# A change to a kernel

A Trainium2 kernel in Tile for eight cores. Each change is traced through the code before it is run; then its result is given, and at the end why.

## The inputs

From the reference program:

~~~python
kernel_name = 'mk_seq_preln_d2_jaxref_r8_3d6d4e'
~~~

The reference program's inputs, by name, type and shape, before any split over the cores:

~~~text
L0_attn_x: bfloat16 [1, 2048, 128]
L0_attn_w_qkv: bfloat16 [384, 128]
L0_attn_w_proj: bfloat16 [128, 128]
L0_attn_q_norm_w: bfloat16 [8]
L0_attn_k_norm_w: bfloat16 [8]
L0_ffn_w_freq_real: bfloat16 [128, 128]
L0_ffn_w_freq_imag: bfloat16 [128, 128]
L0_ffn_bias: bfloat16 [128]
L1_attn_Wq: bfloat16 [128, 128]
L1_attn_bq: bfloat16 [128]
L1_attn_Wk: bfloat16 [128, 128]
L1_attn_bk: bfloat16 [128]
L1_attn_Wv: bfloat16 [128, 128]
L1_attn_bv: bfloat16 [128]
L1_attn_Wo: bfloat16 [128, 128]
L1_attn_bo: bfloat16 [128]
L1_attn_stdp: bfloat16 [16]
L1_ffn_Wq: bfloat16 [128, 2560]
L1_ffn_Wkv: bfloat16 [128, 5120]
L1_ffn_Ws: bfloat16 [128, 40]
L1_ffn_Wd: bfloat16 [128, 40]
L1_ffn_Wo: bfloat16 [64, 640]
~~~

## The kernel

This version passes the check below. Parts that the changes do not touch are left out, as marked.

~~~python
import numpy as np
import ml_dtypes
import concourse.bass as bass
from concourse import mybir
from concourse.ap import AP
F32 = mybir.dt.float32
BF = mybir.dt.bfloat16
F16 = mybir.dt.float16
FR = mybir.dt.float32r
ALU = mybir.AluOpType
ACTF = mybir.ActivationFunctionType
AX = mybir.AxisListType
# ... lines 13 to 18 left out
def input_shard_spec():
    return {
        "L1_ffn_Wq": (None, CORE),
# ... lines 22 to 24 left out
def fast_path(tc, nc, ins, out):
    V, S, G, T, SP = nc.vector, nc.scalar, nc.gpsimd, nc.tensor, nc.sync
    PE_ONLY = {mybir.EngineType.PE}
    S.preload_act_table_set("natural_log_exp_and_others")
    x = ins["L0_attn_x"]
    ident_np = np.eye(128, dtype=np.float32)
# ... lines 31 to 33 left out
    t = np.arange(2048, dtype=np.float32)
    fr = (32.0 ** (-np.arange(0, 8, 2, dtype=np.float32) / 8)).astype(np.float32)
    ang = (t[:, None] * fr[None]).astype(np.float32)
    c_, s_ = np.cos(ang), np.sin(ang)
    cs_np = np.concatenate([c_, c_, s_, s_], 1).astype(np.float32).reshape(16, 128, 16).transpose(1, 0, 2).copy()
# ... lines 39 to 63 left out
    with tc.sbuf_pool(name="cp", bufs=1) as cp, tc.sbuf_pool(name="wk", bufs=2) as wk:
        xs = cp.tile([128, 16, 128], BF, name="xs")
        xv = x[0].rearrange("(t p) d -> p t d", p=128)
        SP.dma_start(out=xs[:, 0:4, :], in_=xv[:, 0:4, :])
        pid = SP.partition_id()
# ... lines 69 to 75 left out
        wq3 = ins["L0_attn_w_qkv"].rearrange("(s r) d -> s r d", s=3)
        qn_, kn_ = ins["L0_attn_q_norm_w"], ins["L0_attn_k_norm_w"]
        S.dma_start(out=cst[:], in_=cst_d[:])
        S.dma_start(out=perm[:], in_=perm_d[:])
        for s in range(3):
            SP.dma_start(out=w3[16 * s:16 * s + 16, :], in_=wq3[s, bass.ds(pid * 16, 16), :])
        SP.dma_start(out=wcol[0:16, :], in_=AP(qn_.tensor, 0, [[0, 2], [1, 8], [1, 1]]))
        SP.dma_start(out=wcol[16:32, :], in_=AP(kn_.tensor, 0, [[0, 2], [1, 8], [1, 1]]))
        S.dma_start(out=xs[:, 4:8, :], in_=xv[:, 4:8, :])
        SP.dma_start(out=cs_sb[:], in_=cs_d[:])
        SP.dma_start(out=qkw[:, 0, :], in_=qn_.partition_broadcast(128))
        SP.dma_start(out=qkw[:, 1, :], in_=kn_.partition_broadcast(128))
        SP.dma_start(out=fold[:], in_=fold_d[:])
        for c in range(2, 4):
            S.dma_start(out=xs[:, 4 * c:4 * c + 4, :], in_=xv[:, 4 * c:4 * c + 4, :])
        dft = cp.tile([128, 768], F32, name="dft")
        SP.dma_start(out=dft[:], in_=dft_d[:])
        sq = {}
        for nm in ["L0_ffn_w_freq_real", "L0_ffn_w_freq_imag", "L0_attn_w_proj", "L1_attn_Wo"]:
            sq[nm] = cp.tile([128, 128], BF, name=nm)
            SP.dma_start(out=sq[nm][:], in_=ins[nm][:, :])
        kvqw = cp.tile([128, 3, 128], BF, name="kvqw")
        for i, nm in enumerate(["L1_attn_Wk", "L1_attn_Wv", "L1_attn_Wq"]):
            SP.dma_start(out=kvqw[:, i, :], in_=ins[nm][:, :])
        bia = cp.tile([128, 5, 128], BF, name="bia")
        for i, nm in enumerate(["L0_ffn_bias", "L1_attn_bk", "L1_attn_bv", "L1_attn_bq", "L1_attn_bo"]):
            SP.dma_start(out=bia[:, i, :], in_=ins[nm].partition_broadcast(128))
        stdb = cp.tile([128, 1], BF, name="stdb")
        std = ins["L1_attn_stdp"]
        SP.dma_start(out=stdb[:], in_=AP(std.tensor, 0, [[1, 16], [0, 8], [1, 1]]))
        xo = cp.tile([128, 2, 128], BF, name="xo")
        SP.dma_start(out=xo[:], in_=x[0][bass.ds(pid * 256, 256), :].rearrange("(a p) d -> p a d", a=2))
        wcf = cp.tile([128, 960], BF, name="wcf")
        SP.dma_start(out=wcf[:, 0:320], in_=ins["L1_ffn_Wkv"][:, bass.ds(pid * 320, 320)])
        SP.dma_start(out=wcf[:, 320:640], in_=ins["L1_ffn_Wq"][:, :])
        SP.dma_start(out=wcf[:, 640:960], in_=ins["L1_ffn_Wkv"][:, bass.ds(pid * 320 + 2560, 320)])
        wgb = cp.tile([128, 80], BF, name="wgb")
        SP.dma_start(out=wgb[:, 0:40], in_=ins["L1_ffn_Wd"][:, :])
        SP.dma_start(out=wgb[:, 40:80], in_=ins["L1_ffn_Ws"][:, :])
        wos = cp.tile([128, 3, 128], BF, name="wos")
        G.memset(wos[:], 0.0)
        wo5 = ins["L1_ffn_Wo"].rearrange("d (e m) -> d e m", e=5)
        SP.dma_start(out=wos[0:64, :, :], in_=wo5[:, 0:5:2, :])
        SP.dma_start(out=wos[64:128, 0:2, :], in_=wo5[:, 1:4:2, :])
        ident = cst[:, 0:128]
        keep = cst[:, 128:256]
        maskq = cst[:, 256:384]
        blkm = dft[:, 256:384]
        identf = dft[:, 384:512]
        QT = cp.tile([128, 2048], F16, name="QT")
        KT = cp.tile([128, 2048], F16, name="KT")
# ... lines 127 to 136 left out
        SP.dma_start(out=KQ[64:128].rearrange("p t a f -> p (t a f)"), in_=zero_d[:])
        G.memset(mc[:], 0.0)
        ident16 = cp.tile([128, 128], F16, name="ident16")[:]
        V.tensor_copy(ident16, ident)
        epsc = cp.tile([128, 3], F32, name="epsc")
        G.memset(epsc[:, 0:1], 1e-5)
        G.memset(epsc[:, 1:2], 1e-6)
        G.memset(epsc[:, 2:3], 1.0)
        wpT = cp.tile([128, 128], F32, name="wpT")
        woT = cp.tile([128, 128], F32, name="woT")
        kvqT = cp.tile([128, 384], F32, name="kvqT")
        Mf = cp.tile([128, 128], F32, name="Mf")
        wg = cp.tile([128, 80], F32, name="wg")
        wgc = cp.tile([128, 80], F32, name="wgc")
        Os = cp.tile([128, 8, 16, 2], F32, name="Os")
        recs = cp.tile([128, 48], F32, name="recs")
        with tc.psum_pool(name="psA", bufs=1) as ps, tc.manual_schedule(engines=PE_ONLY):
            def xtile(dtype=F32):
                return ps.tile([128, 1024 if dtype == F32 else 2048], dtype, name="X", tag="X", bufs=2)
            def misc(dtype=F32):
                turn[0] += 1
                return ps.tile([128, 512 if dtype == F32 else 1024], dtype, name="Z", tag=f"acc{turn[0] % 4}", bufs=1)
# ... lines 159 to 168 left out
            def weights_T():
                pw = misc()
# ... lines 171 to 179 left out
            def prep_x(c):
                pt = xtile(BF)
                for i in range(4):
                    T.transpose(pt[:, i * 128:(i + 1) * 128], xs[:, 4 * c + i, :], ident)
                S.copy(xT[:, c * 512:(c + 1) * 512], pt[:, 0:512])
                st = wk.tile([128, 4, 6], F32, name="st")
                mv = wk.tile([128, 4, 2], F32, name="mv")
                for i in range(4):
                    V.bn_stats(st[:, i, :], xs[:, 4 * c + i, :])
                    V.bn_aggr(mv[:, i, :], st[:, i, :])
                cv = ve[:, 4 * c:4 * c + 4]
                G.tensor_scalar(cv, mv[:, :, 1], 1e-5, None, ALU.add)
            def prep_z(c):
                cv = ve[:, 4 * c:4 * c + 4]
                z = misc()
# ... lines 195 to 200 left out
                S.activation(sqv[:], zv[:, :, 0:32], ACTF.Square)
# ... lines 202 to 204 left out
                G.tensor_scalar(ee[:], cv, 1e-6, None, ALU.mult)
                uu = wk.tile([128, 5, 4], F32, name="uu")
                V.scalar_tensor_tensor(uu[:, 0:4, :], ss[:], 0.125, bc(ee[:].unsqueeze(2), [128, 4, 4]), ALU.mult, ALU.add)
                G.tensor_copy(uu[:, 4, :], cv)
                S.activation(uu[:], uu[:], ACTF.Ln)
                rr = wk.tile([128, 5, 4], F32, name="rr")
                S.activation(rr[:], uu[:], ACTF.Exp, scale=-0.5)
# ... lines 212 to 233 left out
            def prep_t(c):
# ... lines 235 to 238 left out
                cc = slice(c * 512, (c + 1) * 512)
                V.tensor_copy(QT[:, cc], pt2[:, 0:512])
                if c == 0:
                    S.copy(KT[:, cc], pt2[:, 1024:1536])
# ... lines 243 to 251 left out
            def warm(n):
                pw_ = xtile()
                for _ in range(n):
                    T.matmul(pw_[:, 0:384], ident, cst[:, 0:384], start=True, stop=True)
# ... lines 256 to 260 left out
            sg1 = cp.tile([128, 1], F32, name="sg1")
            wr = cp.tile([128, 3, 128], F32, name="wr")
            uv = cp.tile([128, 2, 128], F32, name="uv")
            kvqf = cp.tile([128, 3, 128], F32, name="kvqf")
            kvqm = cp.tile([128, 3], F32, name="kvqm")
            Cc, Sc, C0 = dft[:, 0:128], dft[:, 128:256], dft[:, 512:640]
            def side0():
                G.tensor_copy(wr[:, 0, :], sq["L0_ffn_w_freq_real"][:])
                G.tensor_copy(wr[:, 1, :], sq["L0_ffn_w_freq_imag"][:])
                G.tensor_scalar(wr[:, 2, :], wr[:, 0, :], -1.0, None, ALU.mult)
                G.tensor_copy(wg[:], wgb[:])
                G.tensor_copy(sg1[:], stdb[:])
                S.activation(sg1[:], sg1[:], ACTF.Exp, scale=-1.0)
                G.tensor_scalar(sg1[:], sg1[:], 1.0, None, ALU.add)
                V.reciprocal(sg1[:], sg1[:])
# ... lines 276 to 281 stand in the diff
                    T.matmul(pm0[:, h * 512:h * 512 + 128], QT[64 * h:64 * h + 64, 0:128], KT[64 * h:64 * h + 64, 0:128], start=True, stop=True)
                for h in range(2):
                    T.matmul(pm0[:, h * 512:h * 512 + 128], ident, maskq, start=False, stop=True, skip_group_check=True)
                V.tensor_reduce(mc[:, 32:97:64], pm0[:].rearrange("p (h k) -> p h k", h=2)[:, :, 0:128], AX.X, ALU.max, negate=True)
                pt0 = misc(F16)
                T.transpose(pt0[:, 0:128], mc[:], ident16)
                V.tensor_copy(QT[32:33, 0:128], pt0[32:33, 0:128])
                V.tensor_copy(QT[96:97, 0:128], pt0[96:97, 0:128])
            accs_ = []
            def score(c, grp):
                p = xtile()
                W = 0
                for (j, off, q0, w) in grp:
                    for h in range(2):
                        hs = slice(64 * h, 64 * h + 64)
                        T.matmul(p[:, h * 512 + off:h * 512 + off + w], KT[hs, j * 128:(j + 1) * 128],
                                 QT[hs, c * 512 + q0:c * 512 + q0 + w], start=True, stop=True)
                    if j == 0 and c == 0:
                        for h in range(2):
                            T.matmul(p[:, h * 512:h * 512 + 128], ident, cst[:, 384:512], start=False, stop=True, skip_group_check=True)
                    W = max(W, off + w)
                P = wk.tile([128, 2, 512], FR, name="P", bufs=6)
                S.activation(P[:, :, 0:W], p[:].rearrange("p (h f) -> p h f", h=2)[:, :, 0:W], ACTF.Exp)
                for (j, off, q0, w) in grp:
                    if j >= 4 * c and j > 0:
                        V.scalar_tensor_tensor(P[:, :, off:off + 128], P[:, :, off:off + 128], 3e38,
                                               bc(keep.unsqueeze(1), [128, 2, 128]), ALU.min, ALU.mult)
                return P
            def values(c, grp, P):
                for (j, off, q0, w) in grp:
                    if j == 0:
                        accs_[:] = [ps.tile([128, 512], F32, name="acc", tag=f"acc{2 * (c % 2) + k}", bufs=1) for k in range(2)]
                    for h in range(2):
                        for half in range(2):
                            ks = slice(64 * half, 64 * half + 64)
                            v0 = (2 * j + h) * 128 - 64 * h
                            T.matmul(accs_[half][:, q0:q0 + w], va[ks, v0:v0 + 128], P[ks, h, off:off + w],
                                     start=(j == 0 and h == 0), stop=True, skip_group_check=True)
            def gather_heads(c):
# ... lines 321 to 323 left out
                st = {}
                def part(k):
                    if k == 0:
                        st["po"] = ps.tile([128, 512], F32, name="po", tag=f"acc{2 * (c % 2)}", bufs=1)
                    po = st["po"]
# ... lines 329 to 336 left out
                                            pov[:, a::2, :, 0:8], bc(rv[:, a::2], [128, 2, 2, 8]), ALU.mult)
                return [lambda: part(0), lambda: part(1)]
            seq = []
            for c in range(4):
                gl = [[(j, 0, 0, 512)] for j in range(4 * c + 1)]
                gl.append([(4 * c + 1, 0, 128, 384), (4 * c + 3, 384, 384, 128)])
                gl.append([(4 * c + 2, 0, 256, 256)])
                for k, grp in enumerate(gl):
                    seq.append((c, grp, k == len(gl) - 1))
            hooks = {2: [lambda: prep_t(1)], 5: [lambda: prep_t(2)], 11: [lambda: prep_t(3)]}
            prep_t(0)
            first_rows()
            prep_z(2)
# ... lines 350 to 355 stand in the diff
                if last:
                    f = gather_heads(c)
                    folds.append([3, f[0]])
                    folds.append([4, f[1]])
            for k, (c, grp, last) in enumerate(seq):
                for f in hooks.pop(k, []):
                    f()
                pend.append((c, grp, last, score(c, grp)))
                if len(pend) > 2:
                    retire()
                for f in folds:
                    f[0] -= 1
                while folds and folds[0][0] <= 0:
                    folds.pop(0)[1]()
            while pend:
                retire()
            for f in folds:
                f[1]()
        with tc.psum_pool(name="psR", bufs=1) as ps, tc.manual_schedule(engines=PE_ONLY):
            def atile(dtype=F32):
                return ps.tile([128, 512 if dtype == F32 else 1024], dtype, name="A", tag="A", bufs=6)
            def warm(src, n):
                pw_ = ps.tile([128, 512], F32, name="W", tag="W", bufs=1)
                for _ in range(n):
                    T.matmul(pw_[:, 0:128], identf, src, start=True, stop=True)
            OR0 = cp.tile([128, 8, 32], F32, name="OR0")
# ... lines 382 to 418 stand in the diff
                mv = wk.tile([128, 2, 2], F32, name="lmv")
                rs = wk.tile([128, 2], F32, name="lrs", bufs=4)
                for a in range(2):
                    V.bn_stats(st[:, a, :], src[:, a, :])
                    V.bn_aggr(mv[:, a, :], st[:, a, :])
                S.activation(rs[:], mv[:, :, 1], ACTF.Ln, bias=epsc[:, 0:1])
                S.activation(rs[:], rs[:], ACTF.Exp, scale=-0.5)
                return mv, rs
            def rowsT(src, nm, dst=None):
                pt = atile()
                for a in range(2):
                    T.transpose(pt[:, a * 128:(a + 1) * 128], src[:, a, :], identf)
                xT_ = cp.tile([128, 256], F32, name=nm)
                S.copy(xT_[:], pt[:, 0:256])
# ... lines 433 to 437 left out
            for a in range(2):
                T.transpose(ptO[:, a * 128:(a + 1) * 128], orf[:, a::2], identf)
            oT = cp.tile([128, 256], F32, name="oT")
            S.copy(oT[:], ptO[:, 0:256])
            for a in range(2):
                T.matmul(pav[:, a, :], oT[:, a * 128:(a + 1) * 128], wpT[:], start=True, stop=True)
# ... lines 444 to 452 left out
            for a in range(2):
                T.matmul(pa[:, a * 128:(a + 1) * 128], x1T[:, a * 128:(a + 1) * 128], Mf[:], start=True, stop=True)
# ... lines 455 to 463 left out
            for a in range(2):
                T.matmul(pkv[:, a * 256:(a + 1) * 256], x2T[:, a * 128:(a + 1) * 128], kvqT[:, 0:256], start=True, stop=True)
            pq = atile()
            for a in range(2):
                T.matmul(pq[:, a * 128:(a + 1) * 128], x2T[:, a * 128:(a + 1) * 128], kvqT[:, 256:384], start=True, stop=True)
# ... lines 469 to 474 left out
            S.activation(ke[:], kvu[:, :, 0:128], ACTF.Exp)
# ... lines 476 to 485 left out
            S.copy(kvs[:, 8:9], pkk[:, 128:129])
# ... lines 487 to 495 left out
            S.activation(qe[:], qu[:], ACTF.Exp)
# ... lines 497 to 513 left out
            S.activation(dd[:], pd[:, 0:256], ACTF.Ln, bias=epsc[:, 1:2])
            S.activation(dd[:], dd[:], ACTF.Exp, scale=-1.0)
            aT = cp.tile([128, 256], F32, name="aT")
            V.tensor_tensor(aT[:], pn[:, 0:256], dd[:], ALU.mult)
            pa = atile()
            for a in range(2):
                T.matmul(pa[:, a * 128:(a + 1) * 128], aT[:, a * 128:(a + 1) * 128], woT[:], start=True, stop=True)
            x3 = cp.tile([128, 2, 128], F32, name="x3")
            V.tensor_tensor(x3[:], pa[:, 0:256].rearrange("p (a d) -> p a d", a=2), x2b[:], ALU.add)
            x3T = rowsT(x3, "x3T")
            warm(x3[:, 0, :], 2)
            mv3, r3 = stats(x3)
            xh = cp.tile([128, 2, 128], BF, name="xh")
# ... lines 527 to 532 stand in the diff
            V.tensor_copy(h3b[:], pt[:, 0:256])
            XT = cp.tile([128, 8, 256], BF, name="XT")
            with tc.collective(replica_groups=GROUPS, shared_outs=[XT[:]], sems=1) as cc:
# ... lines 536 to 559 stand in the diff
            md = cp.tile([128, 2, 8, 5], BF, name="md")
            for a in range(2):
                for w, slots in ((0, (5,)), (1, (0, 10))):
                    g0 = a * 16 + w * 8
                    for so in slots:
                        V.scalar_tensor_tensor(gs[:, :, a, so:so + 5], win[:, g0:g0 + 8, :], 2.0, sg[:, g0:g0 + 8, :], ALU.is_ge, ALU.mult)
                G.tensor_scalar(md[:, a], win[:, a * 16:a * 16 + 8, :], 2.0, None, ALU.is_ge)
            GT = cp.tile([128, 8, 30], F32, name="GT")
            with tc.collective(replica_groups=GROUPS, shared_outs=[GT[:]], sems=1) as cc:
# ... lines 569 to 596 stand in the diff
            cnt = {}
            def e1(qc, j, st):
                hf, qq = qc // 2, qc % 2
                p = ps.tile([128, 512], F32, name="X", tag="X", bufs=3)
                tq = 8 * qq + hf
                T.matmul(p[:].rearrange("p (a f) -> p a f", a=4), KQ[:, j, 0, :], KQ[:, tq:tq + 7:2, 1, :], start=True, stop=True)
                st["P"] = wk.tile([128, 512], BF, name="PD", bufs=5)
                S.activation(st["P"][:], p[:], ACTF.Exp, scale=0.125)
            oS = [cp.tile([128, 8, 66], BF, name=f"oS{i}") for i in range(2)]
            G.memset(oS[0][:, :, 64:66], 1.0)
            ok = cp.tile([128, 2, 48], F32, name="ok")
            okm = cp.tile([128, 1], F32, name="okm")
            bad = cp.tile([1, 1], I32, name="bad")
            def e2(qc, j, st):
                hf, qq = qc // 2, qc % 2
                if qc not in accs:
                    accs[qc] = ps.tile([128, 4, 65], F32, name="acc", tag="acc", bufs=2)
# ... lines 614 to 620 stand in the diff
                    rec = recs[:, 32 + 4 * qc:36 + 4 * qc].unsqueeze(2)
                    V.reciprocal(rec, accs[qc][:, :, 64:65])
                    V.tensor_tensor(oS[hf][:, 4 * qq:4 * qq + 4, 0:64], accs[qc][:, :, 0:64], bc(rec, [128, 4, 64]), ALU.mult)
                    if qq == 1:
                        return lambda: owner(hf)
            def owner(hf):
                if hf == 1:
                    V.tensor_scalar(ok[:, 0, :], recs[:], LO_SUM, None, ALU.is_ge)
                    V.scalar_tensor_tensor(ok[:, 1, :], recs[:], HI_SUM, ok[:, 0, :], ALU.is_le, ALU.mult)
                    V.tensor_reduce(okm[:], ok[:, 1, :], AX.X, ALU.min)
                    V.tensor_copy(oS[1][:, :, 64:66], bc(okm[:].unsqueeze(2), [128, 8, 2]))
                OR = cp.tile([128, 8, 66], BF, name=f"OR{hf}")
                with tc.collective(replica_groups=GROUPS, shared_outs=[OR[:]], sems=1) as cc:
# ... lines 634 to 640 left out
                def fin1():
                    pt = misc()
                    for b in range(3):
                        for k, h in enumerate((0, 1, 2, 6, 3, 4, 7, 5)):
                            T.matmul(pt[:, b * 128:(b + 1) * 128], om[:, h, 2 * b:2 * b + 2, :].rearrange("p e d -> p (e d)"), ident, start=(k == 0), stop=(k == 7))
                    omT = cp.tile([128, 3, 128], BF, name=f"omT{hf}")
                    V.tensor_copy(omT[:].rearrange("p b t -> p (b t)"), pt[:, 0:384])
                    def fin2():
                        py = misc()
# ... lines 650 to 658 left out
                        if hf == 1:
                            okr = cp.tile([128, 2], BF, name="okr")
                            V.tensor_reduce(okr[:, 0:1], OR[:, :, 64], AX.X, ALU.min)
                            pb = misc()
# ... lines 663 to 672 left out
            def emit_e():
                qc, j = queue.pop(0)
                st = {}
                e1(qc, j, st)
                clock[0] += 0.48
                pend.append((qc, j, st))
                drain(2)
                while later and later[0][0] <= clock[0]:
                    f = later.pop(0)[1]()
                    if f is not None:
                        later.append((clock[0] + 4.0, f))
            def drain(keep):
                while len(pend) > keep:
                    f = e2(*pend.pop(0))
                    if f is not None:
                        later.append((clock[0] + 1.0, f))
            prep1(0, tiles[0])
            prep1(1, tiles[1])
            for n, tt in enumerate(tiles):
                prep2(n, tt)
                if n + 2 < 16:
                    prep1(n + 2, tiles[n + 2])
                done.append(tt)
                if n == 3:
                    queue += [(0, j) for j in done]
                elif n == 7:
                    queue += [(0, tt)] + [(1, j) for j in done]
                elif n > 7:
                    queue += [(0, tt), (1, tt)]
                elif n > 3:
                    queue += [(0, tt)]
# ... lines 704 to 710 left out
            while later:
                f = later.pop(0)[1]()
                if f is not None:
                    later.append((0, f))
        flag = nc.values_load(bad[0:1, 0:1], min_val=0, max_val=1)
    return flag
def true_max_path(tc, nc, ins, out):
    V, S, G, T, SP = nc.vector, nc.scalar, nc.gpsimd, nc.tensor, nc.sync
    x = ins["L0_attn_x"]
    ident_np = np.eye(128, dtype=ml_dtypes.bfloat16)
# ... lines 721 to 723 left out
    t = np.arange(2048, dtype=np.float32)
    fr = (32.0 ** (-np.arange(0, 8, 2, dtype=np.float32) / 8)).astype(np.float32)
    ang = (t[:, None] * fr[None]).astype(np.float32)
    cs = np.concatenate([np.cos(ang), np.sin(ang)], 1).astype(np.float32)
    cs_np = cs.reshape(16, 128, 8).transpose(1, 0, 2).copy()
# ... lines 729 to 735 left out
    pid = SP.partition_id()
    with tc.sbuf_pool(name="cp", bufs=1) as cp, tc.sbuf_pool(name="wk", bufs=2) as wk, \
            tc.psum_pool(name="ps", bufs=2) as ps:
        def ptile(dtype=F32):
            return ps.tile([128, 1536 if dtype == F32 else 3072], dtype, name="S", tag="S", bufs=2)
        def atile(dtype=F32):
            return ps.tile([128, 512 if dtype == F32 else 1024], dtype, name="A", tag="A", bufs=2)
# ... lines 743 to 746 left out
        SP.dma_start(out=xs[:, 0:4, :], in_=xv[:, 0:4, :])
        S.dma_start(out=cst[:], in_=cst_d[:])
        wq3 = ins["L0_attn_w_qkv"].rearrange("(s r) d -> s r d", s=3)
        for s in range(3):
            SP.dma_start(out=w3[16 * s:16 * s + 16, :], in_=wq3[s, bass.ds(pid * 16, 16), :])
        cs_sb = cp.tile([128, 16, 8], F32, name="cs_sb")
        S.dma_start(out=cs_sb[:], in_=cs_d[:])
        qkw = cp.tile([128, 2, 8], BF, name="qkw")
        S.dma_start(out=qkw[:, 0, :], in_=ins["L0_attn_q_norm_w"].partition_broadcast(128))
        S.dma_start(out=qkw[:, 1, :], in_=ins["L0_attn_k_norm_w"].partition_broadcast(128))
        for c in range(1, 4):
            SP.dma_start(out=xs[:, 4 * c:4 * c + 4, :], in_=xv[:, 4 * c:4 * c + 4, :])
        dft = cp.tile([128, 384], F32, name="dft")
        SP.dma_start(out=dft[:], in_=dft_d[:])
        sq = {}
        for nm in ["L0_attn_w_proj", "L0_ffn_w_freq_real", "L0_ffn_w_freq_imag", "L1_attn_Wq", "L1_attn_Wk", "L1_attn_Wv", "L1_attn_Wo"]:
            sq[nm] = cp.tile([128, 128], BF, name=nm)
            SP.dma_start(out=sq[nm][:], in_=ins[nm][:, :])
        bia = cp.tile([128, 4, 128], BF, name="bia")
        for i, nm in enumerate(["L0_ffn_bias", "L1_attn_bk", "L1_attn_bv", "L1_attn_bo"]):
            SP.dma_start(out=bia[:, i, :], in_=ins[nm].partition_broadcast(128))
        bqs = cp.tile([128, 2], BF, name="bqs")
        SP.dma_start(out=bqs[:, 0:1], in_=ins["L1_attn_bq"].unsqueeze(1))
        std = ins["L1_attn_stdp"]
        SP.dma_start(out=bqs[:, 1:2], in_=AP(std.tensor, 0, [[1, 16], [0, 8], [1, 1]]))
        xo = cp.tile([128, 2, 128], BF, name="xo")
        SP.dma_start(out=xo[:], in_=x[0][bass.ds(pid * 256, 256), :].rearrange("(p a) d -> p a d", a=2))
        wcat = cp.tile([128, 3, 320], BF, name="wcat")
        SP.dma_start(out=wcat[:, 0, :], in_=ins["L1_ffn_Wq"][:, :])
        SP.dma_start(out=wcat[:, 1, :], in_=ins["L1_ffn_Wkv"][:, bass.ds(pid * 320, 320)])
        SP.dma_start(out=wcat[:, 2, :], in_=ins["L1_ffn_Wkv"][:, bass.ds(pid * 320 + 2560, 320)])
        wgb = cp.tile([128, 80], BF, name="wgb")
        SP.dma_start(out=wgb[:, 0:40], in_=ins["L1_ffn_Wd"][:, :])
        SP.dma_start(out=wgb[:, 40:80], in_=ins["L1_ffn_Ws"][:, :])
        wg = cp.tile([128, 80], F32, name="wg")
        G.tensor_copy(wg[:], wgb[:])
        wos = cp.tile([128, 3, 128], BF, name="wos")
        G.memset(wos[:], 0.0)
        wo5 = ins["L1_ffn_Wo"].rearrange("d (e m) -> d e m", e=5)
        SP.dma_start(out=wos[0:64, :, :], in_=wo5[:, 0:5:2, :])
        SP.dma_start(out=wos[64:128, 0:2, :], in_=wo5[:, 1:4:2, :])
        ident = cst[:, 0:128]
        ident16 = cp.tile([128, 128], F16, name="ident16")[:]
        G.tensor_copy(ident16, ident)
        identf = cp.tile([128, 128], F32, name="identf")[:]
        G.tensor_copy(identf, ident)
# ... lines 793 to 804 left out
        def evac_transpose(dst, src, w=128):
            dt = src.dtype
            pt = atile(dt)
            T.transpose(pt[0:dst.shape[0], 0:w], src, (ident16 if dt == F16 else ident)[0:src.shape[0], 0:src.shape[0]])
            V.tensor_copy(dst, pt[0:dst.shape[0], 0:w])
# ... lines 810 to 827 left out
        for qk in range(2):
            for h in range(2):
                g = qk * 2 + h
                for s in range(2):
                    sl = slice(4 * s, 4 * s + 4)
                    so = slice(4 - 4 * s, 8 - 4 * s)
                    G.tensor_tensor(TA[:, :, g, sl], cs_sb[:, :, 0:4], bc(wsc[:, qk:qk + 1, sl], [128, 16, 4]), ALU.mult)
                    wsrc = wng if s == 0 else wsc
                    G.tensor_tensor(TB[:, :, g, sl], cs_sb[:, :, 4:8], bc(wsrc[:, qk:qk + 1, so], [128, 16, 4]), ALU.mult)
# ... lines 837 to 839 left out
        for c in range(4):
            pt = atile(BF)
            for i in range(4):
                T.transpose(pt[:, i * 128:(i + 1) * 128], xs[:, 4 * c + i, :], ident)
            S.copy(xT[:, c * 512:(c + 1) * 512], pt[:, 0:512])
# ... lines 845 to 850 left out
            st = wk.tile([128, 4, 6], F32, name="st")
            mv = wk.tile([128, 4, 2], F32, name="mv")
            for i in range(4):
                V.bn_stats(st[:, i, :], xs[:, 4 * c + i, :])
                V.bn_aggr(mv[:, i, :], st[:, i, :])
            cv = ve[:, 4 * c:4 * c + 4]
            V.tensor_scalar(cv, mv[:, :, 1], 1e-5, None, ALU.add)
            lnv = wk.tile([128, 4], F32, name="lnv")
            S.activation(lnv[:], cv, ACTF.Ln)
            S.activation(rst[:, 4 * c:4 * c + 4], lnv[:], ACTF.Exp, scale=-0.5)
            sqv = wk.tile([128, 4, 32], F32, name="sqv")
            S.activation(sqv[:], zv[:, :, 0:32], ACTF.Square)
# ... lines 863 to 865 left out
            V.tensor_scalar(ee[:], cv, 1e-6, None, ALU.mult)
            uu = wk.tile([128, 4, 4], F32, name="uu")
            V.scalar_tensor_tensor(uu[:], ss[:], 0.125, bc(ee[:].unsqueeze(2), [128, 4, 4]), ALU.mult, ALU.add)
            S.activation(uu[:], uu[:], ACTF.Ln)
            rr = wk.tile([128, 4, 4], F32, name="rr")
            S.activation(rr[:], uu[:], ACTF.Exp, scale=-0.5)
# ... lines 872 to 896 left out
            cc = slice(c * 512, (c + 1) * 512)
            V.tensor_copy(QT[0:64, cc], pt2[0:64, 0:512])
            S.copy(KT[0][0:32, cc], pt2[64:96, 0:512])
            S.copy(KT[1][32:64, cc], pt2[96:128, 0:512])
        wT = {}
        for nm in ["L0_attn_w_proj", "L1_attn_Wq", "L1_attn_Wo"]:
            wT[nm] = cp.tile([128, 128], F32, name="t" + nm)
        wkvT = cp.tile([128, 256], F32, name="wkvT")
        evac_transpose(wT["L0_attn_w_proj"][:], sq["L0_attn_w_proj"][:])
        evac_transpose(wT["L1_attn_Wq"][:], sq["L1_attn_Wq"][:])
        evac_transpose(wkvT[:, 0:128], sq["L1_attn_Wk"][:])
        evac_transpose(wkvT[:, 128:256], sq["L1_attn_Wv"][:])
        sgm = cp.tile([128, 2], F32, name="sgm")
        V.tensor_copy(sgm[:], bqs[:])
        sg1 = cp.tile([128, 1], F32, name="sg1")
        S.activation(sg1[:], sgm[:, 1:2], ACTF.Exp, scale=-1.0)
        V.tensor_scalar(sg1[:], sg1[:], 1.0, None, ALU.add)
        V.reciprocal(sg1[:], sg1[:])
        pto = atile(BF)
        T.transpose(pto[:, 0:128], sq["L1_attn_Wo"][:], ident)
        V.tensor_scalar(wT["L1_attn_Wo"][:], pto[:, 0:128], sg1[:], None, ALU.mult)
        wr = cp.tile([128, 3, 128], F32, name="wr")
        V.tensor_copy(wr[:, 0, :], sq["L0_ffn_w_freq_real"][:])
        V.tensor_copy(wr[:, 1, :], sq["L0_ffn_w_freq_imag"][:])
        V.tensor_scalar(wr[:, 2, :], wr[:, 0, :], -1.0, None, ALU.mult)
        Cc, Sc = dft[:, 0:128], dft[:, 128:256]
        uv = cp.tile([128, 2, 128], F32, name="uv")
        pu = atile()
        T.matmul(pu[:, 0:128], wr[:, 0, :], Cc, start=True, stop=False)
        T.matmul(pu[:, 0:128], wr[:, 1, :], Sc, start=False, stop=True)
        T.matmul(pu[:, 128:256], wr[:, 1, :], Cc, start=True, stop=False)
        T.matmul(pu[:, 128:256], wr[:, 2, :], Sc, start=False, stop=True)
        V.tensor_copy(uv[:, 0, :], pu[:, 0:128])
        V.tensor_scalar(uv[:, 1, :], pu[:, 128:256], -1.0, None, ALU.mult)
        pm = atile()
        T.matmul(pm[:, 0:128], uv[:, 0, :], Cc, start=True, stop=False)
        T.matmul(pm[:, 0:128], uv[:, 1, :], Sc, start=False, stop=True)
        Mf = cp.tile([128, 128], F32, name="Mf")
        V.tensor_scalar(Mf[:], pm[:, 0:128], 1.0 / 128, None, ALU.mult)
        ndA = [cp.tile([128, 16, 128], BF, name=f"ndA{h}") for h in range(2)]
        OT = cp.tile([16, 2048], F32, name="OT")
        def rowmax_diag(nd, nparts, pieces, scr):
# ... lines 939 to 948 left out
            V.tensor_scalar(nd, ident, mm, -1.0, ALU.mult, ALU.mult)
        for c in range(4):
            for h in range(2):
                for qt in range(4 * c, 4 * c + 4):
# ... lines 953 to 955 left out
                    for k0 in range(0, nk, 1536):
                        k1 = min(nk, k0 + 1536)
                        def emit(p, k0=k0, k1=k1, qsl=qsl, h=h, nk=nk):
                            for kk in range(k0, k1, 512):
# ... lines 960 to 962 left out
                                if last:
                                    T.matmul(p[:, ke - 128 - k0:ke - k0], ident, maskq, start=False, stop=True, skip_group_check=True)
                        pieces.append((k1 - k0, emit))
                    rowmax_diag(ndA[h][:, qt, :], len(pieces), pieces, wk)
            banks = []
            for h in range(2):
                for j in range(4 * c):
                    banks.append([(h, j, 0, 4 * c, 512)])
            for h in range(2):
                banks.append([(h, 4 * c, 0, 4 * c, 512)])
                banks.append([(h, 4 * c + 1, 0, 4 * c + 1, 384), (h, 4 * c + 3, 384, 4 * c + 3, 128)])
            banks.append([(0, 4 * c + 2, 0, 4 * c + 2, 256), (1, 4 * c + 2, 256, 4 * c + 2, 256)])
# ... lines 975 to 977 left out
            for g0 in range(0, len(banks), 3):
                grp = banks[g0:g0 + 3]
                p = ptile()
                for b, bank in enumerate(grp):
                    for (h, j, off, qt0, w) in bank:
# ... lines 983 to 986 left out
                        if diag:
                            T.matmul(o[:, 0:128], ident, maskT, start=False, stop=True, skip_group_check=True)
                P = wk.tile([128, 1536], F16, name="P", bufs=3)
                W = 512 * len(grp)
                S.activation(P[:, 0:W], p[:, 0:W], ACTF.Exp)
                for b, bank in enumerate(grp):
                    for (h, j, off, qt0, w) in bank:
                        for a in range(w // 128):
                            po = b * 512 + off + a * 128
                            T.matmul(av[:, h, qt0 + a - 4 * c, 0:17], P[:, po:po + 128], va[:, j, h, 0:17],
# ... lines 997 to 1005 left out
            pt = atile()
            for a in range(4):
                T.transpose(pt[0:16, a * 128:(a + 1) * 128], O[:, a].rearrange("p h d -> p (h d)"), identf)
            V.tensor_copy(OT[:, c * 512:(c + 1) * 512], pt[0:16, 0:512])
# ... lines 1010 to 1013 left out
        def layernorm_T(src, nm):
            st = wk.tile([128, 2, 6], F32, name="lst")
            mv = wk.tile([128, 2, 2], F32, name="lmv")
            for a in range(2):
                V.bn_stats(st[:, a, :], src[:, a, :])
                V.bn_aggr(mv[:, a, :], st[:, a, :])
            rs = wk.tile([128, 2], F32, name="lrs")
            V.tensor_scalar(rs[:], mv[:, :, 1], 1e-5, None, ALU.add)
            S.activation(rs[:], rs[:], ACTF.Ln)
            S.activation(rs[:], rs[:], ACTF.Exp, scale=-0.5)
            xh = wk.tile([128, 2, 128], F32, name="lxh")
            for a in range(2):
                V.tensor_scalar(xh[:, a, :], src[:, a, :], mv[:, a, 0:1], rs[:, a:a + 1], ALU.subtract, ALU.mult)
            pt = atile()
            for a in range(2):
                T.transpose(pt[:, a * 128:(a + 1) * 128], xh[:, a, :], identf)
            xhT = cp.tile([128, 256], F32, name=nm)
            V.tensor_copy(xhT[:], pt[:, 0:256])
            return xhT
        pa = atile()
        for a in range(2):
            T.matmul(pa[:, a * 128:(a + 1) * 128], OTall[:, a::2], wT["L0_attn_w_proj"][:], start=True, stop=True)
# ... lines 1036 to 1041 left out
        for a in range(2):
            T.matmul(pa[:, a * 128:(a + 1) * 128], h1[:, a * 128:(a + 1) * 128], Mf[:], start=True, stop=True)
# ... lines 1044 to 1058 left out
        S.activation(ke[:], ke[:], ACTF.Exp)
# ... lines 1060 to 1067 left out
        blkm = dft[:, 256:384]
# ... lines 1069 to 1079 left out
        S.activation(qe[:], qe[:], ACTF.Exp)
# ... lines 1081 to 1099 left out
        for a in range(2):
            T.matmul(pa[:, a * 128:(a + 1) * 128], aT[:, a * 128:(a + 1) * 128], wT["L1_attn_Wo"][:], start=True, stop=True)
# ... lines 1102 to 1105 left out
        S.copy(h3b[:], h3[:])
# ... lines 1107 to 1111 left out
        pl = atile()
        plv = pl[:, 0:160].rearrange("p (t f) -> p t f", t=2)
        for a in range(2):
            T.matmul(plv[:, a, :], h3[:, a * 128:(a + 1) * 128], wg[:], start=True, stop=True)
        sg = cp.tile([128, 32, 5], F32, name="sg")
        S.activation(sg[:].rearrange("p g e -> p (g e)"), pl[:, 0:160], ACTF.Exp, scale=-1.0)
        V.tensor_scalar(sg[:], sg[:], 1.0, None, ALU.add)
        V.reciprocal(sg[:], sg[:])
        win = cp.tile([128, 32, 5], F32, name="win")
        for e in range(5):
            G.memset(win[:, :, e:e + 1], float(e))
        for d in range(1, 5):
            cmp_ = wk.tile([128, 32, 4], F32, name="cmp")
            cv = cmp_[:, :, 0:5 - d]
            V.tensor_tensor(cv, sg[:, :, 0:5 - d], sg[:, :, d:5], ALU.is_ge)
            V.tensor_tensor(win[:, :, 0:5 - d], win[:, :, 0:5 - d], cv, ALU.add)
            V.tensor_tensor(win[:, :, d:5], win[:, :, d:5], cv, ALU.subtract)
        gs = cp.tile([128, 8, 2, 3, 5], F32, name="gs")
        for a in range(2):
            for w in range(2):
                g0 = a * 16 + w * 8
                if w == 0:
                    V.tensor_scalar(gs[:, :, a, 2, :], win[:, g0:g0 + 8, :], 2.0, None, ALU.is_ge)
                V.scalar_tensor_tensor(gs[:, :, a, w, :], win[:, g0:g0 + 8, :], 2.0, sg[:, g0:g0 + 8, :], ALU.is_ge, ALU.mult)
        GT = cp.tile([128, 8, 30], F32, name="GT")
        with tc.collective(replica_groups=GROUPS, shared_outs=[GT[:]], sems=1) as cc:
            nn = cc.remote_dma_broadcast_einops(GT[:], gs[:].rearrange("p s a g e -> p (s a g e)"), remote_sem=cc.sems[0], rearrange="R p (S f) -> S p R f")
# ... lines 1139 to 1147 left out
        for tt in range(16):
            p = ptile()
            for i in range(3):
                T.matmul(p[:, i * 512:i * 512 + 320], XTf[:, tt * 128:(tt + 1) * 128], wcat[:, i, :], start=True, stop=True)
            G5 = G5s[tt % 2]
            for i in range(3):
                V.tensor_tensor(G5[:, 6 * i:6 * i + 5, :], p[:, i * 512:i * 512 + 320].rearrange("p (e d) -> p e d", e=5),
                                bc(gt[:, tt, (0, 1, 1)[i], :].unsqueeze(2), [128, 5, 64]), ALU.mult)
            o = atile()
            for e in range(6):
                T.matmul(o[:, 0:128], G5[:, 5 + e:7 + e, :].rearrange("p e d -> p (e d)"), ident, start=(e == 0), stop=(e == 5))
            for e in range(3):
                T.matmul(o[:, 128:256], G5[:, 2 * e:2 * e + 2, :].rearrange("p e d -> p (e d)"), ident, start=(e == 0), stop=(e == 2))
            for e in range(5):
                T.matmul(o[:, 256:320], ident, G5[:, 12 + e, :], start=(e == 0), stop=(e == 4))
            S.copy(KD[:, tt * 128:(tt + 1) * 128], o[:, 0:128])
            S.copy(QD[:, tt * 128:(tt + 1) * 128], o[:, 128:256])
# ... lines 1165 to 1170 left out
        for c in range(4):
# ... lines 1172 to 1183 left out
            for g0 in range(0, 16, 3):
# ... lines 1185 to 1190 left out
                P = wk.tile([128, 1536], BF, name="P", bufs=3)
# ... lines 1192 to 1205 left out
            for a in range(4):
                pt = atile(BF)
# ... lines 1208 to 1219 left out
        py = atile()
# ... lines 1221 to 1228 left out
        SP.dma_start(out=out[0].rearrange("(r p a) d -> p r (a d)", r=8, a=2), in_=XF[:])
def kernel(tc, ins, outs):
    nc = tc.nc
    ins = {k: v[:] for k, v in ins.items()}
# ... lines 1233 to 1235 left out
~~~

## The check

Each version is built for the chip and then run in the instruction-level simulator with its race detector on. The run must end, and the outputs must be finite and agree with the reference within bounds. A version can fail by a data race, a semaphore race, a deadlock, NaN or inf, wrong values, a read of memory that it has not written, or a refusal by the build. The simulator fills memory that was never written with NaN and refuses most reads of bytes that still belong to an earlier tile. Tile gives a tile its slot at its first write; tiles of one tag take their slots in the order in which the code first writes them, while other ready work may be reordered; a deadlock over slots is found when the kernel is built.

## Change 1, to the kernel above

~~~diff
--- before.py
+++ after.py
@@ -276,6 +276,38 @@
                 V.tensor_reduce(kvqm[:], kvqw[:], AX.X, ALU.add)
                 G.tensor_scalar(kvqm[:], kvqm[:], 1.0 / 128, None, ALU.mult)
                 G.tensor_tensor(kvqf[:], kvqw[:], bc(kvqm[:].unsqueeze(2), [128, 3, 128]), ALU.subtract)
+            side_tag = ["acc0"]
+            def sidet(dtype=F32):
+                return ps.tile([128, 512 if dtype == F32 else 1024], dtype, name="sd", tag=side_tag[0], bufs=1)
+            def tr_w(dst, src, scale=None):
+                pt = sidet(BF if src.dtype == BF else F32)
+                T.transpose(pt[:, 0:128], src, ident if src.dtype == BF else identf)
+                if scale is None:
+                    V.tensor_copy(dst, pt[:, 0:128])
+                else:
+                    V.tensor_scalar(dst, pt[:, 0:128], scale, None, ALU.mult)
+            def side1():
+                pu = sidet()
+                T.matmul(pu[:, 0:128], wr[:, 0, :], C0, start=True, stop=False)
+                T.matmul(pu[:, 0:128], wr[:, 1, :], Sc, start=False, stop=True)
+                T.matmul(pu[:, 128:256], wr[:, 1, :], C0, start=True, stop=False)
+                T.matmul(pu[:, 128:256], wr[:, 2, :], Sc, start=False, stop=True)
+                V.tensor_copy(uv[:, 0, :], pu[:, 0:128])
+                V.tensor_scalar(uv[:, 1, :], pu[:, 128:256], -1.0, None, ALU.mult)
+            def side2():
+                pm = sidet()
+                T.matmul(pm[:, 0:128], uv[:, 0, :], Cc, start=True, stop=False)
+                T.matmul(pm[:, 0:128], uv[:, 1, :], Sc, start=False, stop=True)
+                V.tensor_scalar(Mf[:], pm[:, 0:128], 1.0 / 128, None, ALU.mult)
+            def side3():
+                pg = sidet()
+                T.matmul(pg[:, 0:80], dft[:, 640:768], wg[:], start=True, stop=True)
+                V.tensor_copy(wgc[:], pg[:, 0:80])
+            sides = [lambda: tr_w(wpT[:], sq["L0_attn_w_proj"][:]), side1, side3, side2,
+                     lambda: tr_w(kvqT[:, 0:128], kvqf[:, 0, :]),
+                     lambda: tr_w(kvqT[:, 128:256], kvqf[:, 1, :]),
+                     lambda: tr_w(kvqT[:, 256:384], kvqf[:, 2, :]),
+                     lambda: tr_w(woT[:], sq["L1_attn_Wo"][:], sg1[:])]
             def first_rows():
                 pm0 = xtile()
                 for h in range(2):
@@ -350,6 +382,8 @@
             prep_z(3)
             side0()
             pend, folds = [], []
+            for k_, f_ in zip((15, 17, 19, 26, 28, 30, 31, 32), sides):
+                hooks.setdefault(k_, []).append(lambda f_=f_, k_=k_: (side_tag.__setitem__(0, "acc3" if k_ < 21 else "acc1"), f_()))
             def retire():
                 c, grp, last, P = pend.pop(0)
                 values(c, grp, P)
@@ -382,37 +416,6 @@
             with tc.collective(replica_groups=GROUPS, shared_outs=[OR0[:]], sems=1) as cc:
                 nn = cc.remote_dma_broadcast_einops(OR0[:], Os[:].rearrange("p s f a -> p (s f a)"), remote_sem=cc.sems[0], rearrange="R p (S f) -> S p R f")
                 cc.wait_inc(cc.sems[0], nn, acquire=[OR0[:]])
-            def tr_w(dst, src, scale=None):
-                pt = atile(BF if src.dtype == BF else F32)
-                T.transpose(pt[:, 0:128], src, ident if src.dtype == BF else identf)
-                if scale is None:
-                    S.copy(dst, pt[:, 0:128])
-                else:
-                    S.activation(dst, pt[:, 0:128], ACTF.Copy, scale=scale)
-            def side1():
-                pu = atile()
-                T.matmul(pu[:, 0:128], wr[:, 0, :], C0, start=True, stop=False)
-                T.matmul(pu[:, 0:128], wr[:, 1, :], Sc, start=False, stop=True)
-                T.matmul(pu[:, 128:256], wr[:, 1, :], C0, start=True, stop=False)
-                T.matmul(pu[:, 128:256], wr[:, 2, :], Sc, start=False, stop=True)
-                S.copy(uv[:, 0, :], pu[:, 0:128])
-                S.activation(uv[:, 1, :], pu[:, 128:256], ACTF.Copy, scale=-1.0)
-            def side2():
-                pm = atile()
-                T.matmul(pm[:, 0:128], uv[:, 0, :], Cc, start=True, stop=False)
-                T.matmul(pm[:, 0:128], uv[:, 1, :], Sc, start=False, stop=True)
-                S.activation(Mf[:], pm[:, 0:128], ACTF.Copy, scale=1.0 / 128)
-            def side3():
-                pg = atile()
-                T.matmul(pg[:, 0:80], dft[:, 640:768], wg[:], start=True, stop=True)
-                S.copy(wgc[:], pg[:, 0:80])
-            sides = [lambda: tr_w(wpT[:], sq["L0_attn_w_proj"][:]), side1, side3, side2,
-                     lambda: tr_w(kvqT[:, 0:128], kvqf[:, 0, :]),
-                     lambda: tr_w(kvqT[:, 128:256], kvqf[:, 1, :]),
-                     lambda: tr_w(kvqT[:, 256:384], kvqf[:, 2, :]),
-                     lambda: tr_w(woT[:], sq["L1_attn_Wo"][:], sg1[:])]
-            for f in sides:
-                f()
             warm(Os[:, 0:4].rearrange("p s f a -> p (s f a)"), 3)
             def stats(src):
                 st = wk.tile([128, 2, 6], F32, name="lst")
@@ -527,6 +530,9 @@
             for a in range(2):
                 V.tensor_scalar(xh[:, a, :], x3[:, a, :], mv3[:, a, 0:1], r3[:, a:a + 1], ALU.subtract, ALU.mult)
             pt = atile(BF)
+            pl = atile()
+            for a in range(2):
+                T.matmul(pl[:, a * 80:(a + 1) * 80], x3T[:, a * 128:(a + 1) * 128], wgc[:], start=True, stop=True)
             for a in range(2):
                 T.transpose(pt[:, a * 128:(a + 1) * 128], xh[:, a, :], ident)
             h3b = cp.tile([128, 256], BF, name="h3b")
@@ -536,24 +542,24 @@
                 nn = cc.remote_dma_broadcast_einops(XT[:], h3b[:], remote_sem=cc.sems[0], repeat="R p f -> S p R f")
                 cc.wait_inc(cc.sems[0], nn, acquire=[XT[:]])
             XTf = XT[:].rearrange("p r f -> p (r f)")
-            pl = atile()
             sg = cp.tile([128, 32, 5], F32, name="sg")
             sgf = sg[:].rearrange("p g e -> p (g e)")
             nr3 = cp.tile([128, 2], F32, name="nr3")
             V.tensor_scalar(nr3[:], r3[:], -1.0, None, ALU.mult)
-            for a in range(2):
-                T.matmul(pl[:, a * 80:(a + 1) * 80], x3T[:, a * 128:(a + 1) * 128], wgc[:], start=True, stop=True)
+            sd = cp.tile([128, 32, 5], F32, name="sd_")
+            sdf = sd[:].rearrange("p g e -> p (g e)")
             for a in range(2):
                 S.activation(sgf[:, a * 80:(a + 1) * 80], pl[:, a * 80:(a + 1) * 80], ACTF.Exp, scale=nr3[:, a:a + 1])
-            S.activation(sgf, sgf, ACTF.Ln, bias=epsc[:, 2:3])
+            V.tensor_scalar(sdf, sgf, 1.0, None, ALU.add)
+            S.activation(sgf, sdf, ACTF.Ln)
             S.activation(sgf, sgf, ACTF.Exp, scale=-1.0)
-            win = cp.tile([128, 32, 5], F32, name="win")
+            win = cp.tile([128, 32, 5], BF, name="win")
             for e in range(5):
                 G.memset(win[:, :, e:e + 1], float(e))
             for d in range(1, 5):
-                cmp_ = wk.tile([128, 32, 4], F32, name="cmp")
+                cmp_ = wk.tile([128, 32, 4], BF, name="cmp")
                 cv = cmp_[:, :, 0:5 - d]
-                V.tensor_tensor(cv, sg[:, :, 0:5 - d], sg[:, :, d:5], ALU.is_ge)
+                V.tensor_tensor(cv, sd[:, :, 0:5 - d], sd[:, :, d:5], ALU.is_le)
                 V.tensor_tensor(win[:, :, 0:5 - d], win[:, :, 0:5 - d], cv, ALU.add)
                 V.tensor_tensor(win[:, :, d:5], win[:, :, d:5], cv, ALU.subtract)
             gs = cp.tile([128, 8, 2, 15], F32, name="gs")
@@ -569,28 +575,32 @@
                 nn = cc.remote_dma_broadcast_einops(GT[:], gs[:].rearrange("p s a g -> p (s a g)"), remote_sem=cc.sems[0], rearrange="R p (S f) -> S p R f")
                 cc.wait_inc(cc.sems[0], nn, acquire=[GT[:]])
             gt = GT[:].rearrange("p r (a g) -> p (r a) g", a=2)
-        W3 = cp.tile([128, 16, 194], BF, name="W3")
-        G.memset(W3[:, :, 192:194], 1.0)
+        W3 = cp.tile([128, 16, 66], BF, name="W3")
+        G.memset(W3[:, :, 64:66], 1.0)
         xfin = out[0].rearrange("(r a p) d -> p r a d", r=8, a=2)
         with tc.psum_pool(name="psD", bufs=1) as ps:
             def misc(dtype=F32):
                 return ps.tile([128, 512 if dtype == F32 else 1024], dtype, name="Z", tag="Z", bufs=1)
+            g5s = {}
             def prep1(n, tt):
-                G5 = wk.tile([128, 15, 64], BF, name="G5", bufs=3)
+                G5 = wk.tile([128, 15, 64], BF, name="G5", bufs=4)
+                g5s[tt] = G5
                 for half, ns in ((0, 8), (1, 7)):
                     p = ps.tile([128, 512], F32, name="PJ", tag="PJ", bufs=2)
                     T.matmul(p[:, 0:ns * 64], XTf[:, tt * 128:(tt + 1) * 128], wcf[:, half * 512:half * 512 + ns * 64], start=True, stop=True)
                     V.tensor_tensor(G5[:, 8 * half:8 * half + ns, :], p[:, 0:ns * 64].rearrange("p (s d) -> p s d", d=64),
                                     bc(gt[:, tt, 8 * half:8 * half + ns].unsqueeze(2), [128, ns, 64]), ALU.mult)
                 g3 = G5[:].rearrange("p (g e) d -> p g e d", g=3)
-                t1 = wk.tile([128, 3, 2, 64], BF, name="t1", bufs=3)
-                V.tensor_tensor(t1[:], g3[:, :, 0:2, :], g3[:, :, 2:4, :], ALU.add)
-                t2 = wk.tile([128, 3, 64], BF, name="t2", bufs=3)
-                G.tensor_tensor(t2[:], t1[:, :, 0, :], t1[:, :, 1, :], ALU.add)
-                G.tensor_tensor(W3[:, tt, 0:192].rearrange("p (g d) -> p g d", g=3), t2[:], g3[:, :, 4, :], ALU.add)
+                t1 = wk.tile([128, 2, 64], BF, name="t1", bufs=3)
+                G.tensor_tensor(t1[:], g3[:, 2, 0:2, :], g3[:, 2, 2:4, :], ALU.add)
+                t2 = wk.tile([128, 64], BF, name="t2", bufs=3)
+                G.tensor_tensor(t2[:], t1[:, 0, :], t1[:, 1, :], ALU.add)
+                G.tensor_tensor(W3[:, tt, 0:64], t2[:], g3[:, 2, 4, :], ALU.add)
             def prep2(n, tt):
-                o = misc(BF)
-                T.transpose(o[:, 0:128], W3[:, tt, 0:128], ident)
+                o = misc()
+                g3 = g5s.pop(tt)[:].rearrange("p (g e) d -> p g e d", g=3)
+                for e in range(5):
+                    T.matmul(o[:, 0:128], g3[:, 0:2, e, :], ident, start=(e == 0), stop=(e == 4))
                 S.copy(KQ[0:64, tt, 0, :], o[0:64, 0:128])
                 S.copy(KQ[0:64, tt, 1, :], o[64:128, 0:128])
             accs = {}
@@ -614,7 +624,7 @@
                     T.matmul(accs[qc][:].rearrange("p a d -> p (a d)"), zer[:, 0:128], zer[:, 0:260], start=True, stop=True)
                     cnt[qc] = 0
                 for a in range(4):
-                    T.matmul(accs[qc][:, a, :], st["P"][:, a * 128:(a + 1) * 128], W3[:, j, 128:193],
+                    T.matmul(accs[qc][:, a, :], st["P"][:, a * 128:(a + 1) * 128], W3[:, j, 0:65],
                              start=False, stop=True, skip_group_check=True)
                 cnt[qc] += 1
                 if cnt[qc] == 16:
~~~

### Trace

1. Hunks in order.
 - Hunk 1 (psA): adds `sidet`, `tr_w`, `side1`–`side3` and `sides`, with PSUM tag `side_tag[0]`; evacuations move to `V`.
 - Hunk 2: hooks at k = 15, 17, 19, 26, 28, 30, 31, 32, on tag acc3 below 21 and acc1 above.
 - Hunk 3 (psR): removes the same side functions and their loop.
 - Hunk 4: `pl = atile()` and its matmuls move ahead of the `pt` transposes.
 - Hunk 5: adds `sd` ("sd_"), takes Ln of `sdf`, makes `win`/`cmp` BF, replaces `is_ge` on `sg` by `is_le` on `sd`.
 - Hunk 6: `W3` shrinks to 66 columns with ones at 64:66; `G5` gets bufs=4 and `g5s`; `t1`/`t2` hold only group 2; `prep2` uses five accumulating matmuls.
 - Hunk 7: `W3[:, j, 0:65]`.

2. Are the psA slots free when the side tiles arrive? `gl` has 4c+1+2 groups: 3, 7, 11, 15, so 36 in all. Indices are c0: 0–2, c1: 3–9, c2: 10–20, c3: 21–35. `if len(pend) > 2: retire()` retires k-2.
 - c=1 (acc2, acc3) has its last group at 9, retired at k=11, where `folds.append([3, ...])` runs. The counter drops at k=11, 12, 13, so part 0 runs at 13 and part 1 at 14.
 - c=3 opens acc2/acc3 when entry 21 retires, at k=23. Hooks 15, 17, 19 on acc3 lie inside 15..22.
 - c=2 (acc0, acc1) retires entry 20 at k=22; its folds run at 24 and 25. Hooks 26 to 32 on acc1 follow, and c=3's `po` uses acc2.
 No side tile separates a live accumulator from its later matmuls.

3. Could the in-order PE wait for ever on a slot? At k=15 the transpose needs the c=1 acc3 tile released. Its readers come from `gather_heads(1)`, emitted by k=14; the exact reads are in left-out lines 321–323, but whichever of them read acc3 precede the hook in code order. At k=23 c=3's acc3 needs `side3`'s `V.tensor_copy(wgc[:], pg[:, 0:80])`, which depends only on that matmul. No wait points forward.

4. Closures and sizes. `lambda f_=f_, k_=k_: (side_tag.__setitem__(...), f_())` binds both values, and tuple order sets the tag before `f_()`. Eight keys meet eight sides, and none equals 2, 5 or 11, so `setdefault` creates lists; all are below 36, so all are popped. The tile is 512×4 = 2048 bytes or 1024×2 = 2048, one bank. psA stays at X 2×2 banks plus four, eight banks.

5. Who writes what the sides read? `wr`, `wg`, `sg1` and `kvqf` come from `side0()`, called before the loop. `sq` and `dft` come from DMAs. `uv` is written at k=17 and read by `side2` at 26. `ident` is used for BF sources and `identf = dft[:, 384:512]` for F32, as each branch selects. The results `wpT`, `Mf`, `wgc`, `kvqT`, `woT` are `cp` tiles allocated before psA and read only in psR. All eight keys ran, so none is left unwritten.

6. Operand legality of the evacuations. VectorE reads PSUM and writes fp32 SBUF; `tr_w` with `scale` passes `sg1[:]`, a [128,1] fp32 SBUF pointer scalar. The Trainium skill (PSUM page) limits a VectorE instruction to one tensor input from PSUM and does not count pointer scalars. `side1` opens a second start group at 128:256 after the group at 0:128 ended; the same page says first_mm clears bits and not data, so columns 0:128 stay readable.

7. Hunk 3 removes only those instructions; the A tag loses eight users. `warm` in psR has its own W tag. No wait belonged to the block beyond those Tile derives.

8. Hunk 4: `pt` is requested first but `pl` is written first; slots go by first write. `pl` reads `x3T` from the earlier `rowsT` and `wgc` from psA. Six A slots hold both tiles. `pl` is read by the Exp before psR closes.

9. Do the gates keep their meaning? `sgf` = e^(-z), `sdf` = 1+e^(-z), Ln then Exp(-1) gives 1/(1+e^(-z)). A larger sigmoid is a smaller `sd`, so `is_le` on `sd` matches `is_ge` on `sg`. Ln overwrites `sgf` after V has read it, an ordinary write-after-read on a tile. `win` starts at e in 0..4 and moves by single units, and it stays within 0..4, exact in BF. The later `scalar_tensor_tensor` mixes BF `win` with F32 `sg`; the printed `P` update likewise combines an FR stream with `keep`, a slice of `cst`. This holds.

10. Does the W3 relayout agree? `wcf` holds Wkv first part, Wq, Wkv second part, so groups 0, 1, 2 are K, Q, V. Before, `W3[:, tt, 0:128]` was K and Q, 128:192 V, 192 the ones. Now 0:64 is V, 64:66 ones, and `W3[:, j, 0:65]` matches the 65-wide `accs`. Only SBUF tiles reach the GpSimd additions. `t1` is [128,2,64] and both `g3[:, 2, 0:2, :]`, `g3[:, 2, 2:4, :]` have that shape.

11. `prep2`: `g3[:, 0:2, e, :]` is [128, 2, 64], steps 320 and 1, as stationary operand. Output row g*64+d, column token, summed over e=0..4 in fp32 with start only at e=0: rows 0:64 K transposed, 64:128 Q, as the two `S.copy` lines expect. Slots 8·half to 8·half+ns cover 0–7 and 8–14, so all 15 are written first. `misc()` is one bank and Z serializes with `fin1` and `fin2`; psD stays at 3+2+2+1 = 8 banks.
 Is an unflattened stationary operand accepted? Other printed lhsT operands are two-dimensional, `om[...]` being flattened, and here g and d cannot merge. The Trainium skill's SBUF page treats later dims as element steps along the partition, and two free dims fit a 4-D operand. The moving operand in `e1` already has two free dims. Nothing printed refuses it, though the builder's check of the stationary shape is not shown; this is the main remaining doubt.

12. G5 lifetime: `prep1(0)`, `prep1(1)`, then `prep2(n)` before `prep1(n+2)`. At n=0 tiles 0 and 1 exist; at n=7 tile 7 is consumed, then tile 9 made; at n=15 only tile 15 remains. Two or three live against four slots, and `g5s.pop(tt)` always finds its key. SBUF: W3 saves 4096 bytes per partition, t1/t2 save 2304, G5 adds 1920, `sd` adds 640 while `win` saves 320 and `cmp` some; a net fall.

13. Weighing: the riskiest new accesses are the side tiles on acc3 and acc1 between live accumulators, closed by the windows 15–22 and 26 onward from `if len(pend) > 2: retire()` and the fold counters. The three-dimensional stationary operand leaves a small chance of a build refusal. No printed line leads to a failure, so the forecast is a pass.

Verdict before the run: it passes the check (chance of passing: 83 in 100).

### Result

The version was refused by the build.

~~~text
AssertionError: matmul: the stationary operand (lhsT) lowers to [[960, 128], [320, 2], [1, 64]], which must be a [K, M] pattern with exactly one free dimension (got 3 dims including the partition dim); slice or rearrange lhsT so its free dims merge (the compiler back end: "RHS AP can only have one free dimension")
~~~

## Trying a fix

Step 11 named the doubt that the message confirms but did not settle it. `G5` has 15 × 64 = 960 elements per partition, and `g=3` makes one group 5 × 64 = 320. So `g3[:, 0:2, e, :]` lowers to [960, 128], [320, 2], [1, 64]. The two free dims cannot merge, because group 1 starts 320 after group 0 and not 64. The new `T.matmul` in `prep2` passes this as lhsT, where one free dim is allowed. A repair can give each group its own stationary slice, 64 contiguous elements. Reordering the slots would also touch `wcf`, `gs` and `prep1`; splitting the matmul stays inside `prep2`. K and Q go to separate columns of rows 0:64, one completed sum after the other. The other stationary operands that the change adds, in the side functions and `pl`, have one free dim.

~~~diff
--- before.py
+++ after.py
@@ -600,8 +600,9 @@
                 o = misc()
                 g3 = g5s.pop(tt)[:].rearrange("p (g e) d -> p g e d", g=3)
-                for e in range(5):
-                    T.matmul(o[:, 0:128], g3[:, 0:2, e, :], ident, start=(e == 0), stop=(e == 4))
+                for g in range(2):
+                    for e in range(5):
+                        T.matmul(o[0:64, g * 128:(g + 1) * 128], g3[:, g, e, :], ident, start=(e == 0), stop=(e == 4))
                 S.copy(KQ[0:64, tt, 0, :], o[0:64, 0:128])
-                S.copy(KQ[0:64, tt, 1, :], o[64:128, 0:128])
+                S.copy(KQ[0:64, tt, 1, :], o[0:64, 128:256])
             accs = {}
             cnt = {}
~~~

Each lhsT becomes [960, 128], [1, 64]. All five K matmuls precede the Q start, which clears written-bits but leaves K's finished data readable, as in `side1`. The 256 fp32 columns fit the 512-column `Z` tile, and both copies read written rows 0:64. The added risk is small; what remains is a fault that the refusal hid, in the gate changes or the side hooks. A pass is likely. Chance of passing: 87 in 100.

The patched version passed the check.

The patched version passed the check, which confirms the cause; it was not run on a chip. The patch cures the fault: both sums are still taken over five slots in PSUM, and the rest of the change stays. It gives up the joint matmul, so each tile takes ten instead of five. No run tested the new column placement, or any hunk of the change, alone.

## Why change 1 failed

The deciding rule comes from the build's message: in a matmul without `perf_mode=DoubleRow`, as here, everything after the partition dim of a stationary operand has to merge into one free dim. Before the change `prep2` met it with `T.transpose(o[:, 0:128], W3[:, tt, 0:128], ident)`, where K and Q lay side by side in one run. Taking them straight from `G5` lost that adjacency.

On a chip. The build refuses this version, so no program exists and nothing reaches a chip.

The trace in hindsight. Step 11 went wrong. It asked the right question, computed "steps 320 and 1" and noted that "g and d cannot merge", then concluded "Nothing printed refuses it" and left the point as a doubt. It leaned on the 4-D operand form, which describes engine operands in general and does not settle how many free dims the build accepts in a stationary operand, and on the moving operand in `e1`, which is the other operand.

The printed code pointed the other way. Stationary operands that span two slots are flattened: `om[:, h, 2 * b:2 * b + 2, :].rearrange("p e d -> p (e d)")` in `fin1`, and `G5[:, 5 + e:7 + e, :].rearrange("p e d -> p (e d)")` in `true_max_path`. The moving operand in `e1` is passed with two free dims, unflattened. Step 11 saw the `om` flattening and gave it too little weight; step 13 then ranked the side tiles as riskiest and said that no printed line leads to a failure, which is false: the new `T.matmul` in `prep2` does. The pool and slot reasoning of steps 2 to 4 agrees with the pass of the patched version, where those lines are unchanged.

To carry over. When a change feeds a new slice to a matmul without `perf_mode=DoubleRow` as lhsT, write out its steps and counts and check that everything after the partition dim merges into one free dim, whose step need not be 1 (`orf[:, a::2]` is accepted); a pattern that is fine as a moving operand does not show that it is fine as the stationary one.
